# A change to a kernel

A Trainium2 kernel in raw Bass. Each change is traced through the code before it is run; then its result is given, and at the end why.

## The inputs

From the reference program:

~~~python
kernel_name = 'mk_gnn_preln_d4_gnn_r64_31b297'
~~~

The reference program's inputs, by name, type and shape:

~~~text
x: float32 [50000, 128]
src: int32 [12500]
dst: int32 [12500]
edge_type_100: int32 [12500]
L0_gnn_Ws: float32 [3, 128, 128]
L0_gnn_att_src: float32 [3, 128]
L0_gnn_att_dst: float32 [3, 128]
L0_gnn_bias: float32 [3, 128]
L1_gnn_basis_weights: float32 [4, 128, 128]
L1_gnn_coefficients: float32 [100, 4]
L1_gnn_loop_weight: float32 [128, 128]
L2_gnn_W_src: float32 [128, 128]
L2_gnn_attn_src: float32 [8, 16]
L2_gnn_attn_dst: float32 [8, 16]
L2_gnn_bias: float32 [128]
L3_gnn_W_neigh: float32 [128, 128]
L3_gnn_b_neigh: float32 [128]
L3_gnn_W_edge: float32 [128, 256]
L3_gnn_b_edge: float32 [128]
L3_gnn_W_lin: float32 [128, 256]
L3_gnn_b_lin: float32 [128]
~~~

## The kernel

This version passes the check below. Parts that the changes do not touch are left out, as marked.

~~~python
import concourse.bass as bass
from concourse import mybir
from contextlib import ExitStack, contextmanager
from itertools import count
F32 = mybir.dt.float32
I32 = mybir.dt.int32
U8 = mybir.dt.uint8
ALU = mybir.AluOpType
ACT = mybir.ActivationFunctionType
AX = mybir.AxisListType
N = 50000
C = 128
# ... lines 13 to 21 left out
class Phase(ExitStack):
# ... lines 23 to 25 left out
    def semaphore(self, name):
# ... lines 27 to 37 left out
    def __init__(self, register, a, b, first=1):
        self.register, self.a, self.b, self.first = register, a, b, first
# ... lines 40 to 63 left out
def stream(eng, *steps):
    deepest = max(lag for _, lag in steps)
    assert deepest <= GE
    with eng.register(f"stream_round_{next(REGISTERS)}") as own:
        def turn(n, round_=None):
# ... lines 69 to 81 left out
T = 100
EP = T * P
J = 4
# ... lines 85 to 87 left out
NODES = 50048
WORDS = 1 + J
# ... lines 90 to 118 left out
        "map_at": sb("map_at", [P, TX], I32),
        "found": sb("found", [P, T, WORDS], I32),
# ... lines 121 to 135 left out
def keys(nc, w, k, f, t, ins):
    with phase(nc) as ctx:
        sb = lambda n, s, d=F32: ctx.enter_context(nc.sbuf_tensor("q_" + n, s, d))
        sem = lambda n: ctx.semaphore("q_" + n)
# ... lines 140 to 172 left out
        KEEP = sb("keep", [P, NODES * WORDS // P], I32)
# ... lines 174 to 188 left out
        s_eq, s_tl, s_oh, s_cf, s_keep, s_shape = (sem(n) for n in "eq tl oh cf keep shape".split())
        block = ctx.enter_context(nc.Block())
# ... lines 191 to 193 left out
        def _(eng):
# ... lines 195 to 200 left out
            eng.dma_start(t["maps"].rearrange("(p n) o -> p (n o)", p=P), KEEP[:, :]).then_inc(s_keep, 16)
# ... lines 202 to 206 left out
            eng.dma_start(t["dst_pad"][1:EP + 1, :].rearrange("(t p) o -> t (p o)", p=P), RF[:, 0, :]).then_inc(s_pad, 16)
            with nc.allow_non_contiguous_dma(reason="two words"):
                eng.dma_start(t["dst_pad"][0:EP + 2:EP + 1, :], ENDS[:, :]).then_inc(s_pad, 16)
            eng.wait_ge(s_pad, 80)
            eng.dma_start(PN[:, 0, :], t["dst_pad"][0:EP, :].rearrange("(t p) o -> t (p o)", p=P)).then_inc(s_pn, 16)
            eng.dma_start(PN[:, 1, :], t["dst_pad"][2:EP + 2, :].rearrange("(t p) o -> t (p o)", p=P)).then_inc(s_pn, 16)
            def rows_in(b, buf):
                eng.dma_start(SB_[:, buf, :], t["src_row"][0:1, bass.ds(b * J * P, J * P)].to_broadcast([P, J * P])).then_inc(s_tb[buf], 16)
                eng.dma_start(TB[:, buf, :], t["type_row"][0:1, bass.ds(b * J * P, J * P)].to_broadcast([P, J * P])).then_inc(s_tb[buf], 16)
# ... lines 216 to 227 left out
        def _(eng):
            nc.gpsimd.memset(RI[:, 0:2, :], N).then_inc(s_fill, 1)
            nc.gpsimd.memset(RI[:, 2:3, :], 0).then_inc(s_fill, 1)
            nc.gpsimd.memset(KEEP[:, :], SKIP).then_inc(s_fill, 1)
            nc.gpsimd.iota(ID[:, :], [[P, T]], base=0, channel_multiplier=1).then_inc(s_pool, 1)
            nc.gpsimd.iota(IR[:, :], [[1, P]], base=0, channel_multiplier=P).then_inc(s_pool, 1)
            nc.gpsimd.iota(DUMPC[:, :], [[1, 1]], base=DUMP, channel_multiplier=1).then_inc(s_pool, 1)
            nc.gpsimd.iota(RELI[:, :], [[1, 1]], base=0, channel_multiplier=1).then_inc(s_pool, 1)
            nc.gpsimd.affine_select(out=UPPER[:, :], in_=w["ones"][:, :], compare_op=ALU.is_gt, fill=0.0, base=0,
                                    pattern=[[1, P]], channel_multiplier=-1).then_inc(s_pool, 1)
            nc.gpsimd.iota(ENDS_I[:, :], [[1, 1]], base=-2, channel_multiplier=1).then_inc(s_pool, 1)
            eng.wait_ge(s_keep, 16)
            eng.wait_ge(s_ix, 1)
            for c in range(T):
                eng.indirect_dma_start(out=t["maps"], out_offset=bass.IndirectOffsetOnAxis(ap=M1[:, c:c + 1], axis=0),
                                       in_=ID[:, c:c + 1], in_offset=None, bounds_check=NODES * WORDS - 1, oob_is_err=False).then_inc(s_map1, 16)
            eng.wait_ge(s_map1, 16 * T)
# ... lines 245 to 271 left out
        def _(eng):
# ... lines 273 to 353 left out
            def block_of(b, buf, loads):
# ... lines 355 to 368 left out
                v.tensor_scalar(k["coef"][:, bass.ds(b * J, J), :], PC[:, 0:J * BASES].rearrange("p (j b) -> p j b", j=J), 1.0, None, ALU.mult).then_inc(s_loop, 1)
# ... lines 370 to 384 left out
        block = ctx.enter_context(nc.Block())
        @block.vector
        def _(eng):
            v = nc.vector
            n = [0]
            def done(ins_):
                n[0] += 1
                ins_.then_inc(s_v, 1)
                eng.wait_ge(s_v, n[0])
            done(v.tensor_copy(k["map_ix"][:, :], f["found"][:, :, 0]))
            done(v.tensor_copy(OWNER[:, :], f["found"][:, :, 1]))
            for j in range(1, J):
                done(v.tensor_copy(TMP[:, :], f["found"][:, :, 1 + j]))
                done(v.tensor_tensor(OWNER[:, :], OWNER[:, :], TMP[:, :], ALU.min))
            done(v.tensor_tensor(OWN[:, :], OWNER[:, :], f["number_f"][:, :], ALU.is_equal))
            done(v.tensor_scalar(TMP[:, :], k["src_col"][:, :], float(-SKIP), None, ALU.add))
            done(v.tensor_tensor(TMQ[:, :], TMP[:, :], OWN[:, :], ALU.mult))
            done(v.tensor_scalar(k["out_s_ix"][:, :], TMQ[:, :], float(SKIP), None, ALU.add))
            done(v.tensor_scalar(TMP[:, :], OWNER[:, :], f["dump"][:, 0:1], None, ALU.subtract))
            done(v.tensor_tensor(TMQ[:, :], TMP[:, :], f["tile_last"][:, :], ALU.mult))
            done(v.tensor_scalar(k["acc_ix"][:, :], TMQ[:, :], f["dump"][:, 0:1], None, ALU.add))
UNITS = 98
RING = 14
SHORT = 7
class Ticks:
    def __init__(self, ctx, name, first, units=UNITS):
        self.sem, self.first, self.last = ctx.semaphore(name), first, first + units
    def stand(self, eng):
        if self.first:
            eng.sem_inc(self.sem, self.first)
class Tick:
    def __init__(self, number_, slot, turn, now=None, following=None):
        self.number, self.slot, self.turn, self.now, self.following = number_, slot, turn, now, following
# ... lines 418 to 442 left out
def local_chain(nc, x, out, w, f, t):
# ... lines 444 to 458 left out
    with phase(nc) as ctx:
# ... lines 460 to 464 left out
        DF, SM, QS, SQ, VE, NS, RS, NM = (sb(n, [P, SHORT, LNS * J]) for n in "df sm qs sq ve ns rs nm".split())
        BT = sb("bt", [P, 2, C])
        GI = sb("gi", [P, 2, PER], I32)
# ... lines 468 to 470 left out
        ticks = lambda n, first, units=UNITS: Ticks(ctx, "a_" + n, first, units)
# ... lines 472 to 483 left out
        sem = lambda n: ctx.semaphore("a_" + n)
# ... lines 485 to 490 left out
        block = ctx.enter_context(nc.Block())
# ... lines 492 to 494 left out
        def _(eng):
            def load(slot, row):
                eng.dma_start(XA[:, slot, :], x_v[bass.ds(row, P), :]).then_inc(loaded[slot], 16)
            def store(slot, row):
                eng.dma_start(out_v[bass.ds(row, P), :], XB[:, slot, :]).then_inc(stored[slot], 16)
            row_of = lambda u: last_row if u == UNITS - 1 else u * P
            def ends(n, i):
                eng.wait_ge(s_got[n], (i - 1) * (2 * WIDE * 16))
                for side, name in enumerate(("xs", "xd")):
                    table = t[name][bass.ds((i - 2) * (PER * P) + n * WIDE * P, WIDE * P), :].rearrange("(c p) n -> p c n", p=P)
                    eng.dma_start(table, GX[:, side, n * WIDE:(n + 1) * WIDE, :]).then_inc(s_put[n], 16)
            def turn(s):
                u = s + AHEAD
                if u < UNITS:
                    if u >= RING:
                        eng.wait_ge(s_state[0].sem, u - RING + BACK + 1)
                    load(u % RING, row_of(u))
# ... lines 512 to 517 left out
            for u in range(AHEAD):
                load(u, row_of(u))
            for s in range(2 * RING):
                turn(s)
            with eng.register("a_first") as own, eng.Fori(2, UNITS // RING - 1) as i:
                for n in range(RING):
                    eng.reg_mov(own, i * RING)
                    first = eng.snap(own)
                    eng.wait_ge(s_state[0].sem, first + (n + AHEAD - RING + BACK + 1))
                    load((n + AHEAD) % RING, (first + (n + AHEAD)) * P)
                    eng.wait_ge(s_state[3].sem, first + (n + 1))
                    store((n - LAYER[3]) % RING, (first + (n - LAYER[3])) * P)
                    if n in range(2, 2 + 2 * GROUPS, 2):
                        ends(n // 2 - 1, i)
            for s in range(UNITS - RING, END):
                turn(s)
# ... lines 534 to 540 left out
        def _(eng):
# ... lines 542 to 548 left out
            def index(T):
                if isinstance(T.turn, int):
                    column = 0
                else:
                    column = (T.turn - 2) * PER
                    eng.wait_ge(s_put[GROUPS - 1], (T.turn - 1) * 32)
                carry_waits(eng, w)
                for n, name in enumerate(("src_ix", "dst_ix")):
                    last = v.tensor_scalar(GI[:, n, :], f[name][:, bass.ds(column, PER)], 0.0, None, ALU.add)
# ... lines 558 to 562 left out
            def round_(T, k):
                T.done(eng, s_squashed[k])
                h = HT[0][:, T.at(ROUND[k], SHORT), :]
                v.tensor_tensor(h, PS[ROUND_BANK[k]][:, :], h, ALU.add).then_inc(s_grown[k].sem, 1)
            def body(T):
                z = T.at(0, SHORT)
# ... lines 569 to 571 left out
                if T.holds(NORM[3]):
                    T.done_before(eng, s_shift)
                    T.done_before(eng, s_turned[3])
                    for j in range(1, J):
                        n = 3 * J + j
                        last = v.tensor_scalar(NR[3][:, T.at(NORM[3], 2), cols(j)], normed_rows(T, 3)[:, cols(j)],
                                               RS[:, T.at(1, SHORT), n:n + 1], NM[:, T.at(1, SHORT), n:n + 1], ALU.mult, ALU.add)
# ... lines 579 to 586 left out
                if T.holds(STATS[0]):
                    eng.wait_ge(loaded[T.at(0, RING)], T.turn * 16 + 16)
# ... lines 589 to 600 left out
                if T.holds(BACK):
                    T.done(eng, s_back)
                    if isinstance(T.turn, int):
# ... lines 604 to 606 left out
                    else:
                        eng.wait_ge(stored[T.at(BACK, RING)], (T.turn - (T.slot < BACK)) * 16)
# ... lines 609 to 630 left out
        def _(eng):
# ... lines 632 to 635 left out
            def own(c):
                if c // J:
                    eng.wait_ge(s_owner[c % J], 16 * (c // J))
                eng.indirect_dma_start(out=t["maps"], out_offset=bass.IndirectOffsetOnAxis(ap=f["own_at"][:, c:c + 1], axis=0),
                                       in_=f["number"][:, c:c + 1], in_offset=None, bounds_check=NODES * WORDS - 1,
                                       oob_is_err=False).then_inc(s_owner[c % J], 16)
            def end_rows(T, n):
                group = n // (2 * WIDE)
                c, side = n // 2, n % 2
                if n == 0:
                    eng.wait_ge(s_index, T.turn - 1)
                if n % (2 * WIDE) == 0:
                    eng.wait_ge(s_put[group], (T.turn - 1) * 32)
                    carry_waits(eng, w)
                eng.indirect_dma_start(out=GX[:, side, c, :], out_offset=None, in_=x,
                                       in_offset=bass.IndirectOffsetOnAxis(ap=GI[:, side, c:c + 1], axis=0),
                                       bounds_check=N - 1, oob_is_err=False).then_inc(s_got[group], 16)
            def body(T):
                z = T.at(0, SHORT)
# ... lines 655 to 669 left out
        def _(eng):
            for s in (*s_normed, *s_relu, *s_squashed):
                s.stand(eng)
            def norm(T, k):
# ... lines 674 to 677 left out
                for j in range(J if k < 3 else 1):
                    n = k * J + j
                    last = nc.scalar.activation(NR[k][:, T.at(NORM[k], 2), cols(j)], normed_rows(T, k)[:, cols(j)], ACT.Identity,
                                                bias=NM[:, T.at(1, SHORT), n:n + 1], scale=RS[:, T.at(1, SHORT), n:n + 1])
                last.then_inc(s_normed[k].sem, 1)
            def relu(T, k):
# ... lines 684 to 686 left out
                nc.scalar.activation(HT[k][:, T.at(TURN[k], 2 if k else SHORT), :], PS[TURN_BANK[k]][:, :], ACT.Relu).then_inc(s_relu[k].sem, 1)
# ... lines 688 to 707 left out
        def _(eng):
# ... lines 709 to 724 left out
            def turn(T, k):
# ... lines 726 to 734 left out
            def round_(T, k):
# ... lines 736 to 739 left out
                nc.tensor.matmul(PS[ROUND_BANK[k]][:, :], w["aug0"][:, k, 0:C], HT[0][:, T.at(ROUND[k], SHORT), :],
                                 start=True, stop=True).then_inc(s_product[k].sem, 1)
            def back(T):
# ... lines 743 to 746 left out
                for j in range(J):
                    last = nc.tensor.transpose(PS[BACK_BANK][:, cols(j)], HT[0][:, T.at(BACK, SHORT), cols(j)], w["ident"][:, :])
# ... lines 749 to 760 left out
            def body(T):
                turn(T, 0)
                round_(T, 0)
                turn(T, 1)
# ... lines 765 to 767 left out
                turn(T, 2)
                layer(T, 1, w["loop"][:, :])
                turn(T, 3)
# ... lines 771 to 773 left out
def setup(nc, w, ins):
    with phase(nc) as ctx:
        sb = lambda n, s: ctx.enter_context(nc.sbuf_tensor(n, s, F32))
        sem = lambda n: ctx.semaphore(n)
# ... lines 778 to 793 left out
        block = ctx.enter_context(nc.Block())
        loads = [
            (w["aug0"][:, :, 0:C], ins["L0_Ws"].rearrange("r i o -> i r o")),
# ... lines 797 to 811 left out
        for r in range(3):
            loads.append((w["b0_rows"][:, r, :], ins["L0_b"][r:r + 1, :].to_broadcast([P, C])))
        @block.sync
        def _(eng):
            for dst, src in loads:
                with nc.allow_non_contiguous_dma(reason="small weights"):
                    eng.dma_start(dst, src).then_inc(s_in, 16)
        @block.gpsimd
        def _(eng):
            nc.gpsimd.memset(w["ident"][:, :], 0.0).then_inc(s_pool, 1)
            nc.gpsimd.memset(w["ones"][:, :], 1.0).then_inc(s_pool, 1)
            nc.gpsimd.memset(w["ln_eps"][:, :], LN_EPS).then_inc(s_pool, 1)
            nc.gpsimd.memset(w["neg_half"][:, :], -0.5).then_inc(s_pool, 1)
            eng.wait_ge(s_pool, 4)
            nc.gpsimd.affine_select(out=w["ident"][:, :], in_=w["ident"][:, :], compare_op=ALU.not_equal, fill=1.0,
                                    base=0, pattern=[[-1, P]], channel_multiplier=1).then_inc(s_pool, 1)
            eng.wait_ge(s_a2, 3)
            nc.gpsimd.affine_select(out=A2[:, :, :], in_=A2[:, :, :], compare_op=ALU.is_ge, fill=0.0,
                                    base=0, pattern=[[0, 2], [-(C // HEADS), HEADS]], channel_multiplier=1).then_inc(s_heads, 1)
            eng.wait_ge(s_heads, 1)
            nc.gpsimd.affine_select(out=A2[:, :, :], in_=A2[:, :, :], compare_op=ALU.is_ge, fill=0.0,
                                    base=C // HEADS - 1, pattern=[[0, 2], [C // HEADS, HEADS]], channel_multiplier=-1).then_inc(s_heads, 1)
        @block.vector
        def _(eng):
            eng.wait_ge(s_in, 16 * len(loads))
            eng.wait_ge(s_pool, 5)
            nc.vector.tensor_scalar(A2[:, 0, :], w["ones"][:, 0:HEADS], AC[:, 0:1], None, ALU.mult).then_inc(s_a2, 1)
            nc.vector.tensor_scalar(A2[:, 1, :], w["ones"][:, 0:HEADS], AC[:, 1:2], None, ALU.mult).then_inc(s_a2, 1)
            nc.vector.tensor_scalar(BNB[:, :], w["ones"][:, :], BNC[:, 0:1], None, ALU.mult).then_inc(s_a2, 1)
            eng.wait_ge(s_pe, 1)
            nc.vector.tensor_copy(w["aug0"][:, :, C:C + 2], PS[:, 0:6].rearrange("p (r a) -> p r a", r=3)).then_inc(s_dve, 1)
            nc.vector.tensor_copy(w["aug2"][:, C:C + 2 * HEADS], PS[:, 16:16 + 2 * HEADS]).then_inc(s_dve, 1)
            nc.vector.tensor_tensor(w["fused3"][:, :], PB[:, 0:C], w["wlT"][:, 0, :], ALU.add).then_inc(s_dve, 1)
            nc.vector.tensor_tensor(w["bias_rows"][1][:, :], PB[:, C:2 * C], w["bl_row"][:, :], ALU.add).then_inc(s_dve, 1)
        @block.tensor
        def _(eng):
            eng.wait_ge(s_in, 16 * len(loads))
            eng.wait_ge(s_heads, 2)
            for r in range(3):
                nc.tensor.matmul(PS[:, 2 * r:2 * r + 2], W0T[:, r, :], A0[:, r, :], start=True, stop=True)
            nc.tensor.matmul(PS[:, 16:16 + 2 * HEADS], W2T[:, :], A2[:, :, :].rearrange("p a h -> p (a h)"), start=True, stop=True)
            nc.tensor.matmul(PB[:, 0:C], WN[:, :], w["wlT"][:, 1, :], start=True, stop=True)
            nc.tensor.matmul(PB[:, C:2 * C], BNB[:, :], w["wlT"][:, 1, :], start=True, stop=True).then_inc(s_pe, 1)
def alloc_weights(nc, ctx):
    sb = lambda n, s: ctx.enter_context(nc.sbuf_tensor("w_" + n, s, F32))
    w = {
        "carrier": ctx.enter_context(nc.semaphore("carrier")),
        "ident": sb("ident", [P, P]), "ones": sb("ones", [P, P]), "neg_half": sb("neg_half", [P, 8]), "ln_eps": sb("ln_eps", [P, 8]),
        "aug0": sb("aug0", [P, 3, C + 2]), "b0_cols": sb("b0_cols", [P, 3]), "b0_rows": sb("b0_rows", [P, 3, C]),
# ... lines 861 to 868 left out
def block_rows(table, b):
    return table[bass.ds(number(b) * (J * P), J * P), :].rearrange("(j p) c -> p j c", p=P)
def tiles_of(x, b):
    return x[:, bass.ds(number(b) * J, J)]
# ... lines 873 to 876 left out
        sem = lambda x: ctx.semaphore(name + x)
# ... lines 878 to 913 left out
class Ends:
    def __init__(self, nc, ctx, name, w, k, t, src_table, dst_table, overlay):
        sem = lambda x: ctx.semaphore(name + x)
# ... lines 917 to 919 left out
        self.IX = ctx.enter_context(nc.sbuf_tensor(name + "_ix", [P, GE, J], I32))
        self.s_index = sem("_index")
        self.s_load = [sem(f"_load{g}") for g in range(GE)]
        self.s_over = [sem(f"_over{g}") for g in range(GE)]
    def load(self, eng, b, g):
        eng.dma_start(self.A[:, g, SRC, :, :], block_rows(self.t[self.src_table], b)).then_inc(self.s_load[g], 16)
        eng.dma_start(self.A[:, g, DST, :, :], block_rows(self.t[self.dst_table], b)).then_inc(self.s_load[g], 16)
    def index(self, eng, b, g):
        wait(eng, self.s_over[g], (b // GE) * (16 * J))
        carry_waits(eng, self.w)
        self.nc.vector.tensor_scalar(self.IX[:, g, :], tiles_of(self.k["map_ix"], b), 0.0, None, ALU.add).then_inc(self.s_index, 1)
    def gather(self, eng, b, g):
        wait(eng, self.s_index, b + 1)
        wait(eng, self.s_load[g], (b // GE + 1) * 32)
        carry_waits(eng, self.w)
        for j in range(J):
            eng.indirect_dma_start(out=self.A[:, g, SRC, j, :], out_offset=None, in_=self.t[self.dst_table],
                                   in_offset=bass.IndirectOffsetOnAxis(ap=self.IX[:, g, j:j + 1], axis=0),
                                   bounds_check=EP - 1, oob_is_err=False).then_inc(self.s_over[g], 16)
    def there(self, eng, b, g, sides=(SRC, DST)):
        if self.overlay and SRC in sides:
            wait(eng, self.s_over[g], (b // GE + 1) * (16 * J))
        wait(eng, self.s_load[g], (b // GE + 1) * 32)
class Moments:
# ... lines 944 to 946 left out
        sem = lambda x: ctx.semaphore(name + x)
# ... lines 948 to 970 left out
    def turn(self, eng, rows, b, last):
# ... lines 972 to 978 left out
            if b and step < self.STEPS:
                self.newton(eng, b - 1, step)
                step += 1
        if b <= last:
            eng.wait_ge(self.s_stats, b + 1)
        for n in range(self.n):
            if b <= last:
                ins_ = v.bn_aggr(self.moments[:, b % self.ring, n, :], self.stats[:, b % self.ring, n, :])
                if n == self.n - 1:
                    ins_.then_inc(self.s_moments, 1)
            if n % 2 and b and step < self.STEPS:
# ... lines 990 to 1000 stand in the diff
        sem = lambda n: ctx.semaphore(pre + n)
        tables = ("xs", "xd") if first else (f"s{r}", f"d{r}")
        A = sb("a", [P, RING, 2, J, C])
        HT = sb("ht", [P, SHORT, 2, J * C])
        NR = HT[:, :, :, :].rearrange("p g s (j c) -> p g s j c", j=J)
        UP = sb("up", [P, SHORT, J, C]) if sigmoid else None
        XS = sb("xs", [P, SHORT, J, C]) if plus_x else None
        BR = sb("bias", [P, CW])
        mo = Moments(nc, ctx, pre + "mo", w, SHORT, 2 * J) if norm else None
        PT = [[ctx.enter_context(nc.psum_tensor(f"{pre}pt{n}{s}", [P, J, C], F32)) for s in range(2)] for n in range(2)]
        PM = [ctx.enter_context(nc.psum_tensor(f"{pre}pm{n}", [P, J, 256], F32)) for n in range(2)]
        s_bias, s_tp, s_ht, s_sig, s_next, s_plus = (sem(n) for n in "bias tp ht sig next plus".split())
# ... lines 1013 to 1018 stand in the diff
        held = lambda side, b: keep[side][:, b * J:(b + 1) * J, :]
        uses = lambda b: b // RING + 1
        @block.sync
        def _(eng):
            def load(b):
                g = b % RING
                if b >= RING:
                    eng.wait_ge(s_out[g], (uses(b) - 1) * OUTS)
                    eng.wait_ge(s_mm[DST], b - RING + 1)
                for side in (SRC, DST):
                    eng.dma_start(A[:, g, side, :, :], block_rows(t[tables[side]], b)).then_inc(s_load[g], 16)
            def load_x(b):
                if b >= SHORT:
                    eng.wait_ge(s_plus, b - SHORT + 1)
                eng.dma_start(XS[:, b % SHORT, :, :], block_rows(t["xs"], b)).then_inc(s_xs[b % SHORT], 16)
            def store(b):
                g = b % RING
                if first:
                    eng.wait_ge(s_normed[DST], b + 1)
                    eng.dma_start(block_rows(t["d0"], b), A[:, g, DST, :, :]).then_inc(s_out[g], 16)
                eng.wait_ge(s_next, b + 1)
                eng.dma_start(block_rows(t[f"s{r + 1}"], b), A[:, g, SRC, :, :]).then_inc(s_out[g], 16)
            for b in range(RING):
                load(b)
                if plus_x and b < SHORT:
                    load_x(b)
            for b in range(BLOCKS):
                store(b)
                if b and b - 1 + RING < BLOCKS:
                    load(b - 1 + RING)
                if plus_x and b + SHORT < BLOCKS:
# ... lines 1050 to 1055 stand in the diff
                for b in range(BLOCKS):
# ... lines 1057 to 1065 stand in the diff
                eng.wait_ge(s_over[g], uses(b) * (16 * J))
            eng.wait_ge(s_load[g], uses(b) * 32)
        @block.vector
        def _(eng):
            v = nc.vector
            v.memset(BR[:, :], 0.0).then_inc(s_bias, 1)
            eng.wait_ge(s_bias, 1)
            v.tensor_copy(BR[:, 0:C], bias_row).then_inc(s_bias, 1)
            eng.wait_ge(s_bias, 2)
            wide = BR[:, None, :].to_broadcast([P, J, CW])
            def hold(b):
                for side in (SRC, DST):
                    eng.wait_ge(s_mm[side], b + 1)
                    v.tensor_tensor(held(("src", "dst")[side], b)[:, :, 0:CW], PM[side][:, :, 0:CW], wide, ALU.add).then_inc(s_keep[side], 1)
            def residual(b):
                g, grow = b % RING, UP[:, b % SHORT, :, :] if sigmoid else held("src", b)[:, :, 0:C]
                if sigmoid:
# ... lines 1083 to 1085 left out
                if plus_x:
                    eng.wait_ge(s_xs[b % SHORT], (b // SHORT + 1) * 16)
                    v.tensor_tensor(grow, grow, XS[:, b % SHORT, :, :], ALU.add).then_inc(s_plus, 1)
# ... lines 1089 to 1092 left out
            for n in range(BLOCKS + residuals):
                if norm and n <= BLOCKS:
                    if n < BLOCKS:
                        there(eng, n)
                    mo.turn(eng, lambda m: A[:, n % RING, m // J, m % J, :], n, BLOCKS - 1)
# ... lines 1098 to 1102 left out
        def _(eng):
            def apply(b):
                g, m = b % RING, b % SHORT
                eng.wait_ge(mo.s_shift, b + 1)
                if normed and b >= SHORT:
                    eng.wait_ge(s_mm[DST], b - SHORT + 1)
# ... lines 1109 to 1115 left out
            def copy(b):
                for side in (SRC, DST):
                    eng.wait_ge(s_tp, b * 2 + side + 1)
                    if b >= SHORT:
                        eng.wait_ge(s_mm[side], b - SHORT + 1)
                    nc.scalar.activation(HT[:, b % SHORT, side, :], PT[b % 2][side][:, :, :].rearrange("p j c -> p (j c)"),
                                         ACT.Relu if normed else ACT.Copy).then_inc(s_ht, 1)
            def squash(b):
                eng.wait_ge(s_keep[SRC], b + 1)
                if b >= SHORT:
                    eng.wait_ge(s_next, b - SHORT + 1)
                nc.scalar.activation(UP[:, b % SHORT, :, :], held("src", b)[:, :, 0:C], ACT.Sigmoid).then_inc(s_sig, 1)
            copies, squashes = (1, 2) if norm else (0, 1)
            for n in range(BLOCKS + squashes):
# ... lines 1130 to 1133 left out
                if sigmoid and 0 <= n - squashes:
                    squash(n - squashes)
        @block.tensor
        def _(eng):
            def turn(b):
                for side in (SRC, DST):
# ... lines 1140 to 1145 left out
                    for j in range(J):
                        rows = NR[:, b % SHORT, side, j, :] if normed else A[:, b % RING, side, j, :]
                        last = nc.tensor.transpose(PT[b % 2][side][:, j, :], rows, w["ident"][:, :])
                    last.then_inc(s_tp, 1)
            def product(b):
                for side in (SRC, DST):
# ... lines 1152 to 1154 left out
                    for j in range(J):
                        last = nc.tensor.matmul(PM[side][:, j, 0:CW], HT[:, b % SHORT, side, cols(j)], rhs, start=True, stop=True)
                    last.then_inc(s_mm[side], 1)
            products = 1 if norm else 0
            for n in range(BLOCKS + products):
                if n < BLOCKS:
                    turn(n)
                if 0 <= n - products:
                    product(n - products)
def attend(nc, w, k, r, heads, keep, wm, ws, whole):
    H = heads
    with phase(nc) as ctx:
        pre = f"t{r}_"
        sb = lambda n, s, d=F32: ctx.enter_context(nc.sbuf_tensor(pre + n, s, d))
        sem = lambda n: ctx.semaphore(pre + n)
# ... lines 1170 to 1181 left out
        block = ctx.enter_context(nc.Block())
# ... lines 1183 to 1187 left out
        def _(eng):
            for h in range(H):
                nc.tensor.transpose(PC[0:T, h, :], keep["dst"][:, :, C + H + h], idp)
                nc.tensor.transpose(PA[0:T, h, :], keep["src"][:, :, C + h], idp)
                last = nc.tensor.transpose(PB[0:T, h, :], keep["dst"][:, :, C + h], idp)
            last.then_inc(s_rows, 1)
            for n in range(CARRIES):
                eng.wait_ge(s_edge, n + 1)
                nc.tensor.transpose(PX[0:H, 0:T], EDGE[:, :], idt).then_inc(s_edge_t, 1)
                eng.wait_ge(s_carry, n + 1)
                nc.tensor.transpose(PX[0:T, 256:256 + H], RS[:, :], idh).then_inc(s_carry_t, 1)
            eng.wait_ge(s_alpha, 1)
            for h in range(H):
                last = nc.tensor.transpose(PA[:, h, 0:T], SC[:, h, :], idt)
            last.then_inc(s_cols, 1)
            eng.wait_ge(s_alpha, 2)
            for h in range(H):
                last = nc.tensor.transpose(PB[:, h, 0:T], ES[:, h, :], idt)
            last.then_inc(s_cols, 1)
        @block.scalar
        def _(eng):
            eng.wait_ge(s_exp_in, 1)
            nc.scalar.activation(flat(SC[:, :, :]), flat(SC[:, :, :]), ACT.Exp).then_inc(s_exp, 1)
            eng.wait_ge(s_exp_in, 2)
            nc.scalar.activation(flat(ES[:, :, :]), flat(ES[:, :, :]), ACT.Exp).then_inc(s_exp, 1)
            eng.wait_ge(s_cols, 1)
            nc.scalar.activation(wm[:, :, 0:H], PA[:, 0:H, 0:T].rearrange("p h t -> p t h"), ACT.Copy)
        @block.vector
        def _(eng):
# ... lines 1217 to 1285 left out
            done(v.tensor_copy(ws[:, :, 0:H], PB[:, 0:H, 0:T].rearrange("p h t -> p t h")))
def aggregate(nc, w, k, t, r, kind, heads, keep, wm, ws, plus_x, first, f=None):
    H = heads
    sigmoid = kind == "sigmoid"
    BANKS = -(-BLOCKS // J)
    with phase(nc) as ctx:
        pre = f"c{r}_"
        sb = lambda n, s, d=F32: ctx.enter_context(nc.sbuf_tensor(pre + n, s, d))
        sem = lambda n: ctx.semaphore(pre + n)
        KB = sb("kb", [P, GE, J, P]) if first else None
# ... lines 1296 to 1298 left out
        XD = sb("xd", [P, GE, J, C]) if plus_x else None
# ... lines 1300 to 1310 left out
        s_load = [sem(f"load{g}") for g in range(GE)]
        s_xd = [sem(f"xd{g}") for g in range(GE)]
        s_out = [sem(f"out{g}") for g in range(GE)]
        block = ctx.enter_context(nc.Block())
        heads_of = lambda x: x.rearrange("p j (h c) -> p j h c", h=H)
        over = lambda x: x[:, :, :, None].to_broadcast([P, J, H, C // H])
        rows = lambda side, b: tiles_of(keep[side], b)[:, :, 0:C]
        sel_rows = lambda b: t["sel"][bass.ds(number(b) * P, P), :]
# ... lines 1319 to 1321 left out
        def _(eng):
            def load(b, g):
                if first:
                    wait(eng, s_sel, b - GE + 1)
                    carry_waits(eng, w)
                    eng.dma_start(KB[:, g, :, :].rearrange("p j q -> p (j q)"),
                                  t["dst_row"][0:1, bass.ds(number(b) * (J * P), J * P)].to_broadcast([P, J * P])).then_inc(s_kb[g], 16)
# ... lines 1329 to 1332 left out
                wait(eng, s_out[g], (b // GE) * 16)
                carry_waits(eng, w)
                eng.dma_start(A[:, g, :, :], block_rows(t[f"d{r}"], b)).then_inc(s_load[g], 16)
                if plus_x:
                    eng.dma_start(XD[:, g, :, :], block_rows(t["xd"], b)).then_inc(s_xd[g], 16)
            def store_sel(b, g):
                wait(eng, s_sel, b + 1)
                carry_waits(eng, w)
                eng.dma_start(sel_rows(b), SEL8[:, g, :, :].rearrange("p j q -> p (j q)")).then_inc(s_sel_out[g], 16)
            def store(b, g):
                wait(eng, s_next, b + 1)
                carry_waits(eng, w)
                eng.dma_start(block_rows(t[f"d{r + 1}"], b), A[:, g, :, :]).then_inc(s_out[g], 16)
            stream(eng, (load, 0), *([(store_sel, 2)] if first else []), (store, 3))
            for g in range(GE):
# ... lines 1348 to 1362 stand in the diff
                def plus(b, g):
                    wait(eng, s_load[g], (b // GE + 1) * 16)
                    wait(eng, s_xd[g], (b // GE + 1) * 16)
                    nc.gpsimd.tensor_tensor(A[:, g, :, :], A[:, g, :, :], XD[:, g, :, :], ALU.add).then_inc(s_x, 1)
                stream(eng, (plus, 0))
        @block.vector
        def _(eng):
            v = nc.vector
            def select(b, g):
                wait(eng, s_kb[g], (b // GE + 1) * 16)
                wait(eng, s_sel_out[g], (b // GE) * 16)
                wait(eng, s_wide, b - GE + 1)
                carry_waits(eng, w)
                v.tensor_tensor(SEL8[:, g, :, :], KB[:, g, :, :], tiles_of(k["dst_col"], b)[:, :, None].to_broadcast([P, J, P]), ALU.is_equal).then_inc(s_sel, 1)
            def messages(b, g):
                v.tensor_tensor(heads_of(rows("src", b)), heads_of(rows("src", b)), over(tiles_of(wm, b)[:, :, 0:H]), ALU.mult).then_inc(s_ms, 1)
            stream(eng, (messages, 0))
            for b in range(ON_ACT, BLOCKS):
                v.tensor_tensor(heads_of(rows("dst", b)), heads_of(rows("dst", b)), over(tiles_of(ws, b)[:, :, 0:H]), ALU.mult).then_inc(s_own, 1)
# ... lines 1382 to 1391 left out
            def add(b, g):
                wait(eng, s_sig if sigmoid else s_u, b + 1)
                wait(eng, s_load[g], (b // GE + 1) * 16)
                if plus_x:
                    wait(eng, s_x, b + 1)
                v.tensor_tensor(A[:, g, :, :], PS[g][:, :, :], A[:, g, :, :], ALU.add).then_inc(s_next, 1)
            stream(eng, *([(select, 0), (update, 1), (add, 2)] if first else [(update, 0), (add, 1)]))
        @block.scalar
        def _(eng):
            for n in range(BANKS):
                for b in in_bank(n):
                    if b < ON_ACT:
                        for j in range(J):
                            m = b * J + j
                            last = nc.scalar.activation(keep["dst"][:, m, 0:C], keep["dst"][:, m, 0:C], ACT.Copy, scale=ws[:, m, 0:1])
# ... lines 1407 to 1414 left out
            for n, row in enumerate((0, P - 1)):
                eng.dma_start(ENDT[:, 2 + n:3 + n, :], keep["src"][row:row + 1, :, 0:C]).then_inc(s_endt, 16)
            eng.wait_ge(s_new, 1)
            for n, row in enumerate((0, P - 1)):
                eng.dma_start(keep["src"][row:row + 1, :, 0:C], NEW[:, n:n + 1, :]).then_inc(s_fix, 16)
            def widen(b, g):
                if first:
# ... lines 1422 to 1429 left out
            stream(eng, (widen, 0), *([(squash, 1)] if sigmoid else []))
        @block.tensor
        def _(eng):
            for n in range(BANKS):
                for b in in_bank(n):
                    eng.wait_ge(s_ms, b + 1)
                    for j in range(J):
                        m = b * J + j
                        last = nc.tensor.matmul(PQ[n][0:2 * J, b - n * J, :], k["end_of"][:, m, :], keep["src"][:, m, 0:C],
# ... lines 1439 to 1446 left out
            def tiles(b, g):
                wait(eng, s_wide, b + 1)
                wait(eng, s_next, b - GE + 1)
                for j in range(J):
                    last = nc.tensor.matmul(PS[g][:, j, :], SEL[:, g, j, :], keep["src"][:, bass.ds(number(b) * J + j, 1), 0:C].rearrange("p o c -> p (o c)"),
# ... lines 1452 to 1454 left out
def relate(nc, w, k, t, r):
    M = C + 1
    with phase(nc) as ctx:
        pre = f"r{r}_"
        sb = lambda n, s: ctx.enter_context(nc.sbuf_tensor(pre + n, s, F32))
        sem = lambda n: ctx.semaphore(pre + n)
# ... lines 1461 to 1480 left out
        s_out = [sem(f"out{g}") for g in range(GE)]
        block = ctx.enter_context(nc.Block())
        @block.sync
        def _(eng):
            def load(b, g):
                wait(eng, s_out[g], (b // GE) * 32)
                carry_waits(eng, w)
                ends.load(eng, b, g)
                wait(eng, s_sel, (b - GE + 1) * 2)
                carry_waits(eng, w)
                eng.dma_start(KB[:, g, :, :].rearrange("p j q -> p (j q)"),
                              t["dst_row"][0:1, bass.ds(number(b) * (J * P), J * P)].to_broadcast([P, J * P])).then_inc(s_kb[g], 16)
            def store(b, g):
                wait(eng, s_next, b + 1)
                carry_waits(eng, w)
                eng.dma_start(block_rows(t[f"s{r + 1}"], b), A[:, g, SRC, :, :]).then_inc(s_out[g], 16)
                wait(eng, s_next_dst, b + 1)
                carry_waits(eng, w)
                eng.dma_start(block_rows(t[f"d{r + 1}"], b), A[:, g, DST, :, :]).then_inc(s_out[g], 16)
            stream(eng, (load, 0), (store, 4))
            for g in range(GE):
                eng.wait_ge(s_out[g], 32 * ROUNDS_E)
        @block.gpsimd
        def _(eng):
            def mean(b, g):
                wait(eng, s_deg, b + 1)
                wait(eng, s_next_dst, b - GE + 1)
                nc.gpsimd.tensor_tensor(DN[:, g, :, 0], DN[:, g, :, 0], w["neg_half"][:, 0:J], ALU.pow).then_inc(s_pow, 1)
                wait(eng, s_pow, b + 1)
                nc.gpsimd.tensor_tensor(UP[:, g, :, :], SUM[:, g, :, 0:C], DN[:, g, :, :].to_broadcast([P, J, C]), ALU.mult).then_inc(s_mean, 1)
            stream(eng, (lambda b, g: ends.gather(eng, b, g), 0), (lambda b, g: nb.invert(eng, b, g), 1), (mean, 2))
# ... lines 1512 to 1557 left out
        def _(eng):
            def apply(b, g):
                wait(eng, s_num, b - GE + 1)
                nb.apply_scalar(eng, NR[:, g, DST, :, :], A[:, g, DST, :, :], DST, b, g)
            def copy(b, g):
                for side in (SRC, DST):
                    wait(eng, s_tp, b * 2 + side + 1)
                    nc.scalar.activation(HT[:, g, side, :], PT[side][:, :, :].rearrange("p j c -> p (j c)"), ACT.Relu).then_inc(s_ht, 1)
            def loop(b, g):
                wait(eng, s_mm, b * 2 + 2)
                nc.scalar.activation(LOOP[:, g, :, :], PM[DST][:, :, :], ACT.Copy).then_inc(s_loop, 1)
            def sums(b, g):
                wait(eng, s_mean, b - GE + 1)
                for j in range(J):
                    wait(eng, s_pe, b * J + j + 1)
                    nc.scalar.activation(SUM[:, g, j, :], PS[j % 2][:, 0:M], ACT.Copy).then_inc(s_sum, 1)
            stream(eng, (apply, 0), (copy, 0), (loop, 0), (sums, 0))
        @block.tensor
        def _(eng):
            eng.wait_ge(s_zero, 2)
            def turn(b, g):
# ... lines 1579 to 1608 left out
            stream(eng, (turn, 0), (product, 0), (tiles, 0))
def edge_messages(nc, w, k, t, r, out):
    M = C + 1
    MAP, HOLD, ACC, OUT = range(4)
    with phase(nc) as ctx:
        sb = lambda n, s, d=F32: ctx.enter_context(nc.sbuf_tensor("e_" + n, s, d))
        sem = lambda n: ctx.semaphore("e_" + n)
        IX = sb("ix", [P, GE, 4, J], I32)
# ... lines 1617 to 1633 left out
        s_load = [sem(f"load{g}") for g in range(GE)]
        s_over = [sem(f"over{g}") for g in range(GE)]
        s_hold = [sem(f"hold{g}") for g in range(GE)]
        s_out = [sem(f"out{g}") for g in range(GE)]
        s_gt_out = [sem(f"gt_out{g}") for g in range(GE)]
        s_sz_out = [sem(f"sz_out{g}") for g in range(GE)]
        block = ctx.enter_context(nc.Block())
        @block.sync
        def _(eng):
            def load(b, g):
                wait(eng, s_sz_out[g], (b // GE) * 16)
                carry_waits(eng, w)
                eng.dma_start(A[:, g, SRC, :, :], block_rows(t[f"s{r}"], b)).then_inc(s_load[g], 16)
                wait(eng, s_sel, b - GE + 1)
                carry_waits(eng, w)
                eng.dma_start(KB[:, g, :, :].rearrange("p j q -> p (j q)"),
                              t["src_row"][0:1, bass.ds(number(b) * (J * P), J * P)].to_broadcast([P, J * P])).then_inc(s_kb[g], 16)
            def store(b, g):
                wait(eng, s_gt, b * 2 + 1)
                carry_waits(eng, w)
                eng.dma_start(t["gt"][bass.ds(number(b) * P, P), :], GT[:, g, SRC, :]).then_inc(s_gt_out[g], 16)
                wait(eng, s_z, (b + 1) * 2)
                carry_waits(eng, w)
                eng.dma_start(block_rows(t["sz"], b), A[:, g, SRC, :, :]).then_inc(s_sz_out[g], 16)
            stream(eng, (load, 0), (store, 3))
            for g in range(GE):
                eng.wait_ge(s_gt_out[g], 16 * ROUNDS_E)
                eng.wait_ge(s_sz_out[g], 16 * ROUNDS_E)
        @block.gpsimd
        def _(eng):
            def gather(b, g, what, side, j, s):
                eng.indirect_dma_start(out=A[:, g, side, j, :], out_offset=None, in_=t[f"d{r}"],
                                       in_offset=bass.IndirectOffsetOnAxis(ap=IX[:, g, what, j:j + 1], axis=0),
                                       bounds_check=EP - 1, oob_is_err=False).then_inc(s, 16)
            def transfers(j):
                def states(b, g):
                    if j == 0:
                        wait(eng, s_ix, b + 1)
                        wait(eng, s_load[g], (b // GE + 1) * 16)
                        wait(eng, s_out[g], (b // GE) * (16 * J))
                    carry_waits(eng, w)
                    gather(b, g, MAP, SRC, j, s_over[g])
                    gather(b, g, HOLD, DST, j, s_hold[g])
                def results(b, g):
# ... lines 1678 to 1680 left out
                    eng.indirect_dma_start(out=t["acc"], out_offset=bass.IndirectOffsetOnAxis(ap=IX[:, g, ACC, j:j + 1], axis=0),
                                           in_=TOT[:, g, j, :], in_offset=None, compute_op=ALU.add).then_inc(s_acc, 16)
                    wait(eng, s_d, (b + 1) * 2)
                    carry_waits(eng, w)
                    eng.indirect_dma_start(out=out, out_offset=bass.IndirectOffsetOnAxis(ap=IX[:, g, OUT, j:j + 1], axis=0),
                                           in_=A[:, g, DST, j, :], in_offset=None,
                                           bounds_check=N - 1, oob_is_err=False).then_inc(s_out[g], 16)
# ... lines 1688 to 1690 left out
            for g in range(GE):
                eng.wait_ge(s_out[g], 16 * J * ROUNDS_E)
        @block.vector
        def _(eng):
            v = nc.vector
            v.memset(MS[:, :, :, C:M], 1.0).then_inc(s_one, 1)
            def index(b, g):
                for s in (s_out[g], s_over[g], s_hold[g]):
# ... lines 1699 to 1705 left out
            def stats(b, g):
                wait(eng, s_over[g], (b // GE + 1) * (16 * J))
# ... lines 1708 to 1761 left out
        def _(eng):
            eng.wait_ge(s_one, 1)
            def turn(b, g):
# ... lines 1765 to 1795 left out
            stream(eng, (turn, 0), (product, 0), (edges, 0))
def edge_outputs(nc, w, k, t, out):
    M = C + 1
    with phase(nc) as ctx:
        sb = lambda n, s, d=F32: ctx.enter_context(nc.sbuf_tensor("o_" + n, s, d))
        sem = lambda n: ctx.semaphore("o_" + n)
        IX = sb("ix", [P, GE, J], I32)
# ... lines 1803 to 1810 left out
        s_load = [sem(f"load{g}") for g in range(GE)]
        s_out = [sem(f"out{g}") for g in range(GE)]
        block = ctx.enter_context(nc.Block())
        before = lambda b, g: b - (1 if g == 0 else 2)
        @block.sync
        def _(eng):
            def load(b, g):
                wait(eng, s_out[g], (b // GE) * (16 * J))
                carry_waits(eng, w)
                eng.dma_start(ACC[:, g, :, :], block_rows(t["acc"], b)).then_inc(s_load[g], 16)
                eng.dma_start(GT[:, g, :], t["gt"][bass.ds(number(b) * P, P), :]).then_inc(s_load[g], 16)
                eng.dma_start(SZ[:, g, :, :], block_rows(t["sz"], b)).then_inc(s_load[g], 16)
            stream(eng, (load, 0))
        @block.gpsimd
        def _(eng):
            def write(b, g):
                wait(eng, s_ix, b + 1)
                wait(eng, s_out_in, b + 1)
                carry_waits(eng, w)
                for j in range(J):
                    eng.indirect_dma_start(out=out, out_offset=bass.IndirectOffsetOnAxis(ap=IX[:, g, j:j + 1], axis=0),
                                           in_=SZ[:, g, j, :], in_offset=None,
                                           bounds_check=N - 1, oob_is_err=False).then_inc(s_out[g], 16)
            stream(eng, (write, 0))
            for g in range(GE):
                eng.wait_ge(s_out[g], 16 * J * ROUNDS_E)
        @block.vector
        def _(eng):
            v = nc.vector
            def count_(b, g):
                wait(eng, s_out[g], (b // GE) * (16 * J))
                carry_waits(eng, w)
                v.tensor_scalar(IX[:, g, :], tiles_of(k["out_s_ix"], b), 0.0, None, ALU.add).then_inc(s_ix, 1)
                wait(eng, s_load[g], (b // GE + 1) * 48)
# ... lines 1845 to 1858 left out
        def _(eng):
            def turn(b, g):
                wait(eng, s_load[g], (b // GE + 1) * 48)
                wait(eng, s_s, before(b, g) + 1)
                for j in range(J):
                    last = nc.tensor.transpose(PT[g % 2][:, j, :], ACC[:, g, j, 0:C], w["ident"][:, :])
                last.then_inc(s_tp, 1)
            def product(b, g):
                wait(eng, s_s, b + 1)
                wait(eng, s_up, before(b, g) + 1)
                for j in range(J):
                    last = nc.tensor.matmul(PM[g % 2][:, j, :], GT[:, g, j * C:(j + 1) * C], w["wlT"][:, 1, :], start=True, stop=True)
                last.then_inc(s_mm, 1)
            stream(eng, (turn, 0), (product, 0))
def held(nc, ctx, name, width):
    return {s: ctx.enter_context(nc.sbuf_tensor(f"{name}_{s}", [P, T, width], F32)) for s in ("src", "dst")}
def softmax_weights(nc, ctx, name, heads):
    return [ctx.enter_context(nc.sbuf_tensor(f"{name}_{s}_weight", [P, T, heads], F32)) for s in ("edge", "self")]
def layer0_at_edges(nc, w, k, f, t):
# ... lines 1878 to 1888 stand in the diff
        keep, (wm, ws) = held(nc, ctx, "layer2", C + 2 * HEADS), softmax_weights(nc, ctx, "layer2", HEADS)
        project(nc, w, k, t, 4, HEADS, w["aug2"][:, :], w["bias_rows"][0][:, :], "normed", False, keep)
        attend(nc, w, k, 4, HEADS, keep, wm, ws, False)
        aggregate(nc, w, k, t, 4, "linear", HEADS, keep, wm, ws, False, False)
def program(nc, ins, out):
    with ExitStack() as ctx:
        w = alloc_weights(nc, ctx)
        setup(nc, w, ins)
        t = alloc_tables(nc)
        k = alloc_keys(nc, ctx, w)
        with ExitStack() as search:
            f = alloc_search(nc, search)
# ... lines 1901 to 1906 left out
def kernel(**a):
# ... lines 1908 to 1926 left out
    ins = {k: nc.dram_tensor("in_" + k, v.shape, mybir.dt.from_np(v.dtype), kind="ExternalInput").ap() for k, v in arrays.items()}
    out = nc.dram_tensor("out", (N, C), F32, kind="ExternalOutput").ap()
# ... lines 1929 to 1931 left out
~~~

## The check

Each version is built for the chip and then run in the instruction-level simulator with its race detector on. The run must end, and the outputs must be finite and agree with the reference within bounds. A version can fail by a data race, a semaphore race, a deadlock, NaN or inf, wrong values, a read of memory that it has not written, or a refusal by the build. The simulator fills memory that was never written with NaN and refuses most reads of bytes that still belong to an earlier tile. The race detector takes semaphore waits and drains, with what follows from them, as order. Queue order serves between TensorE's matmuls and transposes, except in the row-tile case below; on another engine it does not order a compute instruction's write after an earlier compute instruction's read, whatever the distance. It also counts as data races, when nothing orders them, two engines on one PSUM bank and 32-partition quadrant, reads included; two matmuls from different row tiles of one tiling mode into one bank and quadrant; and two Pool instructions in which different Q7 cores both read or both write the same 16 partitions, the cores being counted from each operand's start partition. A wait on an engine's compute instruction covers its earlier compute instructions. Most reads of SBUF or PSUM bytes last written under another tensor's name are refused, padding included.

## Change 1, to the kernel above

~~~diff
--- before.py
+++ after.py
@@ -990,11 +990,11 @@
                 self.newton(eng, b - 1, step)
                 step += 1
         assert not b or step == self.STEPS
-def project(nc, w, k, t, r, heads, rhs, bias_row, kind, plus_x, keep):
+def project(nc, w, k, t, r, heads, rhs, bias_row, kind, plus_x, keep, f=None):
     CW = C + 2 * heads
     first, normed = kind == "first", kind == "normed"
     sigmoid, norm, overlay = not normed, kind != "plain", not first
-    RING, SHORT = 7, 3
+    RING, SHORT, FLIGHT = 7, 3, 4
     with phase(nc) as ctx:
         pre = f"p{r}_"
         sb = lambda n, s, d=F32: ctx.enter_context(nc.sbuf_tensor(pre + n, s, d))
@@ -1013,6 +1013,7 @@
         s_normed, s_mm, s_keep = ([sem(f"{n}{side}") for side in ("src", "dst")] for n in ("normed_", "mm_", "keep_"))
         s_load, s_over, s_out = ([sem(f"{n}{g}") for g in range(RING)] for n in ("load", "over", "out"))
         s_xs = [sem(f"xs{g}") for g in range(SHORT)]
+        s_found = sem("found")
         OUTS = 32 if first else 16
         block = ctx.enter_context(nc.Block())
         cols = lambda j: slice(j * C, (j + 1) * C)
@@ -1050,6 +1051,10 @@
                     load_x(b + SHORT)
             for g in range(RING):
                 eng.wait_ge(s_out[g], OUTS * len(range(g, BLOCKS, RING)))
+        def landed(eng, m):
+            if m >= 0:
+                b, j = divmod(m, J)
+                eng.wait_ge(s_over[b % RING], (uses(b) - 1) * (16 * J) + 16 * (j + 1))
         if overlay:
             @block.gpsimd
             def _(eng):
@@ -1057,9 +1062,20 @@
                     g = b % RING
                     eng.wait_ge(s_load[g], uses(b) * 32)
                     for j in range(J):
+                        landed(eng, b * J + j - FLIGHT)
                         eng.indirect_dma_start(out=A[:, g, SRC, j, :], out_offset=None, in_=t[f"d{r}"],
                                                in_offset=bass.IndirectOffsetOnAxis(ap=k["map_ix"][:, b * J + j:b * J + j + 1], axis=0),
                                                bounds_check=EP - 1, oob_is_err=False).then_inc(s_over[g], 16)
+        if first:
+            @block.gpsimd
+            def _(eng):
+                for n in range(T):
+                    if n >= FLIGHT:
+                        eng.wait_ge(s_found, 16 * (n - FLIGHT + 1))
+                    eng.indirect_dma_start(out=f["found"][:, n, :], out_offset=None, in_=t["maps"].rearrange("(n a) o -> n (a o)", a=WORDS),
+                                           in_offset=bass.IndirectOffsetOnAxis(ap=f["map_at"][:, n:n + 1], axis=0),
+                                           bounds_check=NODES - 1, oob_is_err=False).then_inc(s_found, 16)
+                eng.wait_ge(s_found, 16 * T)
         def there(eng, b, side=None):
             g = b % RING
             if overlay and side != DST:
@@ -1348,15 +1364,6 @@
                 eng.wait_ge(s_out[g], 16 * ROUNDS_E)
                 if first:
                     eng.wait_ge(s_sel_out[g], 16 * ROUNDS_E)
-        if first:
-            s_found = sem("found")
-            @block.gpsimd
-            def _(eng):
-                for n in range(T):
-                    eng.indirect_dma_start(out=f["found"][:, n, :], out_offset=None, in_=t["maps"].rearrange("(n a) o -> n (a o)", a=WORDS),
-                                           in_offset=bass.IndirectOffsetOnAxis(ap=f["map_at"][:, n:n + 1], axis=0),
-                                           bounds_check=NODES - 1, oob_is_err=False).then_inc(s_found, 16)
-                eng.wait_ge(s_found, 16 * T)
         if plus_x:
             @block.gpsimd
             def _(eng):
@@ -1878,11 +1885,11 @@
     with ExitStack() as ctx:
         keep, (wm, ws) = held(nc, ctx, "layer0", C + 2), softmax_weights(nc, ctx, "layer0", 1)
         for r in range(3):
-            project(nc, w, k, t, r, 1, w["aug0"][:, r, :], w["b0_rows"][:, r, :], "plain" if r else "first", r == 2, keep)
-            attend(nc, w, k, r, 1, keep, wm, ws, True)
-            aggregate(nc, w, k, t, r, "sigmoid", 1, keep, wm, ws, r == 2, r == 0, f)
+            project(nc, w, k, t, r, 1, w["aug0"][:, r, :], w["b0_rows"][:, r, :], "plain" if r else "first", r == 2, keep, f)
             if r == 0:
                 rows_found(nc, k, f)
+            attend(nc, w, k, r, 1, keep, wm, ws, True)
+            aggregate(nc, w, k, t, r, "sigmoid", 1, keep, wm, ws, r == 2, r == 0)
 def layers12_at_edges(nc, w, k, t):
     relate(nc, w, k, t, 3)
     with ExitStack() as ctx:
~~~

### Trace

1. The hunks, in order.
 - `project` gains `f=None`, and `FLIGHT = 4` joins `RING, SHORT = 7, 3`.
 - A semaphore `s_found` is added to every `project` phase.
 - A helper `landed(eng, m)` waits on `s_over[b % RING]`. It is called before each overlay gather into `A[:, g, SRC, j, :]`.
 - For `first`, a new gpsimd body gathers `t["maps"]` into `f["found"]`, with a wait on `s_found` from trip 4 onwards.
 - The equivalent gpsimd body, which had no wait inside its loop, leaves `aggregate`.
 - `layer0_at_edges` passes `f` to `project`, calls `rows_found` after `project` for r = 0, and drops `f` from `aggregate`.

2. Engine bodies. Do two gpsimd bodies now meet in one block? `overlay` is `not first`, so r = 0 gets only the found loop and the later phases only the overlay loop. In `aggregate` with r = 0, `plus_x` is false, so the removed body was alone there. The new semaphore takes the prefix `pre`, so in the first phase it is `p0_found`. No buffer is added, so there is no space sum to form.

3. Producers of the moved reads. Is `t["maps"]` complete by `project` 0? It is written by the fill from `KEEP` and the indirect DMAs of `keys`, and by `own(c)` in `local_chain`. The wait that ends `own` and the order of the calls in `program` stand in left-out lines. The old reader sat in `aggregate` 0, and what ran between the two places was `project` 0 and `attend` 0. The old calls gave neither of them `f`, and the printed lines of `project` name only `t["d0"]`, `t["s1"]`, `xs` and `xd`. None of these writes `maps`, `map_at` or `found`, so the earlier reader sees the same bytes.

4. Consumer of the moved result. `rows_found` reads `f["found"]` and writes `k["map_ix"]`, `k["out_s_ix"]` and `k["acc_ix"]`. The found loop ends with `eng.wait_ge(s_found, 16 * T)`, which is 1600 for T = 100. All 100 DMAs add 16 each, so 1600 is met only when every one has landed. `rows_found` follows in its own phase. The first printed reader of `map_ix` is `project` with r = 1, after it. The removed block took its own final wait along, and the new one carries the same wait.

5. Does the added throttle in the found loop deadlock? Trips n = 0 to 3 issue without a wait. Trip 4 waits for 16*(4-4+1) = 16, with 4*16 = 64 promised by DMAs already issued. Trip 50 waits for 16*47 = 752, with 800 promised. Trip 99 waits for 16*96 = 1536, with 1584 promised. Every wait is below what has been issued, so none hangs.

6. Which increments can meet the wait of trip 4? Gathers 0, 1, 2 and 3 are all in flight, each with `.then_inc(s_found, 16)` on the one semaphore. The wait for 16 is meant for gather 0. The Trainium skill's page "DMA: Bandwidth & Descriptors" states that two DMAs through the same engine are not ordered in completion, and that when DMAs in flight share a semaphore a later one's engine completions can fill the count; it asks for one semaphore per in-flight slot. Nothing else orders gather 0 ahead of gathers 1 to 3, as all four were issued with no wait between them. So the value 16 can come from gather 1, from gather 2, or from parts of several.

7. Is trip 4 an isolated start-up case? At trip 50 the wait for 752 names gather 46, and gathers 46 to 49 may all be outstanding. The previous wait reached only 736, a count those same later gathers can supply too. The ambiguity lasts through trip 99, whose wait for 1536 faces 1584 promised. Only the final 1600 is exact.

8. The overlay loop, r = 1. `landed(eng, b * J + j - FLIGHT)` with J = FLIGHT = 4 names block b-1 and the same j. For b = 0 every m is negative and no wait is issued. For b = 1, j = 0, m = 0, and the wait is `s_over[0] >= 16` while four gathers of block 0 each add 16 to `s_over[0]`. For j = 1 the value is 32 and for j = 2 it is 48, each with 64 promised. For j = 3 it is 64, which is exact. For b = 8, m = 28 gives block 7, uses 2, slot 0, value 64 + 16 = 80 with 128 promised. The last block (b = 24, as T / J = 25) waits on block 23: slot 2, uses 4, value 192 + 16 = 208 of 256 for j = 0. Three waits in four are partial counts over concurrent DMAs.

9. Does a partial count also endanger data? In the found loop each trip writes a different `found[:, n, :]` and reads a different `map_at` column, so the throttle orders no shared bytes. In the overlay loop each gather has its own j of slot g, and slot reuse goes through `s_load[g]`, which `load` issues after `s_out[g]` and `s_mm[DST]`. `there` waits for `uses(b) * (16 * J)`, the full total. So data ordering rests on exact waits, and no data race or wrong value follows. The fault stays with the semaphore.

10. How do printed neighbours handle the same need? `own(c)` throttles to J in flight with `s_owner[c % J]`, one semaphore per slot, so its wait for `16 * (c // J)` is the full sum of what was issued on that semaphore. `Ends.there` and `keys` wait for full sums. The new waits differ in kind: the semaphore they watch carries younger outstanding increments.

11. Operands are otherwise as before: the same `indirect_dma_start` form, the same bounds `NODES - 1` and `EP - 1`, and int32 index columns. No PSUM is touched.

12. Weighing. Reads, lifetimes, data order and liveness close. What remains is that a wait for 16 on `s_found` in the first `project` phase can be met by the increments of any of four unordered DMAs, and the `s_over` waits repeat it for r = 1 onwards. The pattern is present on every schedule and is met first at trip 4 of the found loop. It matches the check's semaphore race, a wait that different increments can meet. The remaining doubt is whether the detector treats gathers from one queue as completing in order. The forecast is a semaphore race.

Verdict before the run: it fails with a semaphore race (chance of passing: 14 in 100).

### Result

The version failed with a semaphore race.

~~~text
SemaphoreRace: Pool (I-9497) waits for semaphore $141 p0_found >= 16, which can be met by Pool (I-9485) (incremented it to 16) and also by Pool (I-9494) (incremented it to 64): on hardware the wait may pass after either.
~~~

## Trying a fix

Step 6 found it: I-9497 is trip 4 of the found loop, waiting for `p0_found` >= 16, while I-9485 (to 16) and I-9494 (to 64) are gathers 0 and 3. Step 8 names the same slip in `landed`. Both waits must count everything issued on their semaphore.

~~~diff
--- before.py
+++ after.py
@@ -1053,7 +1053,7 @@
                 eng.wait_ge(s_out[g], OUTS * len(range(g, BLOCKS, RING)))
         def landed(eng, m):
-            if m >= 0:
-                b, j = divmod(m, J)
-                eng.wait_ge(s_over[b % RING], (uses(b) - 1) * (16 * J) + 16 * (j + 1))
+            if m >= 0 and m % J == 0:
+                b = m // J
+                eng.wait_ge(s_over[b % RING], uses(b) * (16 * J))
         if overlay:
             @block.gpsimd
@@ -1071,6 +1071,6 @@
             def _(eng):
                 for n in range(T):
-                    if n >= FLIGHT:
-                        eng.wait_ge(s_found, 16 * (n - FLIGHT + 1))
+                    if n and n % FLIGHT == 0:
+                        eng.wait_ge(s_found, 16 * n)
                     eng.indirect_dma_start(out=f["found"][:, n, :], out_offset=None, in_=t["maps"].rearrange("(n a) o -> n (a o)", a=WORDS),
                                            in_offset=bass.IndirectOffsetOnAxis(ap=f["map_at"][:, n:n + 1], axis=0),
~~~

Trip 4 now waits for 64 of 64, trip 96 for 1536 of 1536; block 1 waits for 64 on `s_over[0]`, block 8 for 128 on `s_over[0]`. Later increments follow these waits, so neither count is ambiguous. At most four gathers stay in flight, no semaphore is added, and all counted gathers are already issued, so nothing hangs. A fault of the moved `rows_found`, hidden until now, is the remaining risk. Chance of passing: 85 in 100.

The patched version passed the check.

The pass confirms that both exact counts hold; the patched version was not run on a chip, and the `landed` hunk was not tested alone. The patch cures the fault but adds more order than needed: trip 4 waits for gathers 0 to 3 where gather 0 alone was wanted, so the sliding window becomes batches of four. "must count everything issued" is too strong: an uncounted increment ordered after the counted ones is safe.

## Why change 1 failed

A wait for at least a count of DMAs in flight is safe from another DMA's increment that it does not count only where that increment is ordered after the wait or after the increments counted. The check lists a semaphore race as a failure, and queue order supplied neither order here. Before the change, the loop had only the full-sum `eng.wait_ge(s_found, 16 * T)`, which one set of increments meets.

On a chip the early wait would only loosen a throttle: every gather writes its own `found[:, n, :]`, and that final wait stays exact. The result shows only the checker objecting; it was not run on a chip.

The trace in hindsight. Step 6 decided it, and the recounts in steps 7 and 8 hold: 752 of 800 at trip 50, 1536 of 1584 at trip 99, and 80 of 128 and 208 of 256 for the overlay. Step 10's claim on `keys` rests partly on left-out lines, since only two of the DMAs behind `eng.wait_ge(s_pad, 80)` are printed; step 3 likewise leaves the wait that ends `own` and the order of the calls in `program` to left-out lines. In step 7 gather 49 cannot help to supply the previous count of 736, because trip 49 issues it after that wait; gathers 46 to 48 can. The result settles the doubt in step 12: queue order did not count. The message named only `p0_found`; the partial `s_over` counts of step 8 were not reported by any run, and the patched version has none.

To carry over. When a throttle is added to a loop of DMAs, count how many are outstanding on the awaited semaphore at each wait: a threshold below the sum already issued can be met by a younger DMA that nothing orders after the counted ones. One semaphore for each in-flight lane avoids this; a wait for the whole sum is also exact, but drains the window.
